# A change to a kernel

A Trainium2 kernel in raw Bass. Each change is traced through the code before it is run; then its result is given, and at the end why.

## The kernel

This version passes the check below.

~~~python
from contextlib import ExitStack
import concourse.bass as bass
from concourse import mybir
F32 = mybir.dt.float32
F32R = mybir.dt.float32r
BF16 = mybir.dt.bfloat16
I32 = mybir.dt.int32
U32 = mybir.dt.uint32
ALU = mybir.AluOpType
ACT = mybir.ActivationFunctionType
P = 128
LOG_P = 7
QUAD = 32
GROUP = P // QUAD
TILES = 2
FPB = 4
UNIT = 8
RING = 3
STAGE = 8 * P
TABLED = [6, 7, 8, 9, 20, 21, 22]
def feature_order(nemb):
    return [0] + [1 + f for f in range(nemb) if f not in TABLED] + [1 + f for f in TABLED]
def dlrm_tower(nc, dense, ids, tables, w1, b1, w2, b2, w3, out):
    B = dense.shape[0]
    NEMB = len(tables)
    NF = NEMB + 1
    order = feature_order(NEMB)
    NT = len(TABLED)
    NG = NF - NT
    H1, H2 = w1.shape[1], w2.shape[1]
    PASSES = B // (P * TILES)
    NS = P * TILES
    TG = -(-NG // FPB)
    UNITS = P // (GROUP * UNIT)
    ZC = -(-(NF - 1) // GROUP)
    ZQ = (NF - 1) - GROUP * (ZC - 1)
    C1, O1, O2 = ZC + 1, H1 // P, H2 // P
    PAIRS = NF * (NF - 1) // 2
    TC = STAGE // P
    ROWS = [tables[f].shape[0] for f in TABLED]
    ids_t = ids.rearrange("(t p) f -> t p f", p=P)
    dense_t = dense.rearrange("(t p) d -> t p d", p=P)
    out_row = out.rearrange("b a -> a b")
    def fills(mlp):
        tail = lambda *f: list(f) if mlp else []
        o = [("turn", 0, g) for g in range(TG)]
        o += [("look", 0), ("look", 1)] + tail(("l1", 0))
        o += [("look", 2), ("look", 3)] + tail(("l1", 1))
        o += [("look", 4), ("look", 5)] + tail(("l2",))
        o += [("look", t) for t in range(6, NT)]
        o += [("turn", 1, g) for g in range(TG)] + tail(("l3",))
        return o
    FIRST, STEADY = fills(False), fills(True)
    LAST = [("l1", 0), ("l1", 1), ("l2",), ("l3",)]
    assert len(STEADY) % RING == 0
    def fill_number(i, what):
        if isinstance(i, int) and i == 0:
            return FIRST.index(what)
        plan = LAST if isinstance(i, int) and i == PASSES else STEADY
        return (i - 1) * len(STEADY) + len(FIRST) + plan.index(what)
    def bank(i, what):
        if isinstance(i, int):
            return fill_number(i, what) % RING
        return (len(FIRST) + STEADY.index(what)) % RING
    with ExitStack() as ctx:
        def sb(name, shape, dt=F32):
            return ctx.enter_context(nc.sbuf_tensor(name, shape, dt))
        def psum(name, shape):
            return ctx.enter_context(nc.psum_tensor(name, shape, F32))
        def sem(name):
            return ctx.enter_context(nc.semaphore(name))
        idx = sb("idx", [P, TILES, NEMB], I32)
        emb = sb("emb", [P, TILES, NG, P])
        xt = sb("xt", [P, TILES, P, QUAD])
        ident = sb("ident", [P, P])
        row_of_int = sb("row_of_int", [P, TC], I32)
        row_of = sb("row_of", [P, TC])
        pick = sb("pick", [2 * NT, NT, P], BF16)
        ids_turned = sb("ids_turned", [2 * NT, B], BF16)
        table = sb("table", [P, NT, 2, TC, P], F32R)
        onehot = sb("onehot", [P, 2, TC, NS], F32R)
        zs = sb("zs", [P, C1, NS])
        zs_hi = sb("zs_hi", [P, C1, NS], F32R)
        zs_lo = sb("zs_lo", [P, C1, NS], F32R)
        w1_hi = sb("w1_hi", [P, C1, H1], F32R)
        w1_lo = sb("w1_lo", [P, C1, H1], F32R)
        w2_hi = sb("w2_hi", [P, O1, H2], F32R)
        w2_lo = sb("w2_lo", [P, O1, H2], F32R)
        w3s = sb("w3s", [P, O2])
        b2s = sb("b2s", [P, O2])
        h1_hi = sb("h1_hi", [P, O1, NS], F32R)
        h1_lo = sb("h1_lo", [P, O1, NS], F32R)
        h2 = sb("h2", [P, O2, NS])
        yrow = sb("yrow", [1, NS])
        ring = [psum(f"ring{r}", [P, 512]) for r in range(RING)]
        idb = psum("idb", [P, 2, NS])
        zps = [psum(f"zps{e}", [P, UNIT, P]) for e in range(2)]
        scratch = xt[:, 1, :, :].rearrange("p s f -> p (s f)")
        NB_T = B // P
        ids_all = scratch[:, 0:NB_T * NEMB].bitcast(I32).rearrange("p (t f) -> p t f", f=NEMB)
        at = NB_T * NEMB
        halves_int = scratch[:, at:at + NB_T * 2 * NT].bitcast(I32).rearrange("p (t h) -> p t h", h=2 * NT)
        at += NB_T * 2 * NT
        halves = scratch[:, at:at + NB_T * 2 * NT].rearrange("p (t h) -> p t h", h=2 * NT)
        stage = [zs[:, :, :].rearrange("p c s -> p (c s)")[:, h * STAGE:(h + 1) * STAGE] for h in range(2)]
        WPC = STAGE // H1
        PIECES = [("table", t) for t in range(NT)] + [("w2", 0)] + [("w1", c) for c in range(0, C1, WPC)]
        consts_zero = sem("consts_zero")
        consts_made = sem("consts_made")
        stage_zero = sem("stage_zero")
        stage_loaded = [sem(f"stage_loaded{h}") for h in range(2)]
        piece_hi = sem("piece_hi")
        piece_lo = sem("piece_lo")
        small_loaded = sem("small_loaded")
        ids_loaded = sem("ids_loaded")
        halves_step = sem("halves_step")
        ids_turned_full = sem("ids_turned_full")
        ids_turned_taken = sem("ids_turned_taken")
        xt_padded = sem("xt_padded")
        bias_step = sem("bias_step")
        idx_ready = [sem(f"idx_ready{k}") for k in range(TILES)]
        dense_ready = [sem(f"dense_ready{k}") for k in range(TILES)]
        tile_opened = sem("tile_opened")
        turn_done = [sem(f"turn_done{k}") for k in range(TILES)]
        gathered = [[sem(f"gathered{k}_{g}") for g in range(TG)] for k in range(TILES)]
        ring_full = sem("ring_full")
        ring_taken = sem("ring_taken")
        idb_opened = sem("idb_opened")
        idb_full = sem("idb_full")
        onehot_made = sem("onehot_made")
        onehot_used = sem("onehot_used")
        z_full = [sem(f"z_full{e}") for e in range(2)]
        z_taken = [sem(f"z_taken{e}") for e in range(2)]
        zs_hi_made = sem("zs_hi_made")
        zs_lo_made = sem("zs_lo_made")
        h1_hi_made = sem("h1_hi_made")
        h1_lo_made = sem("h1_lo_made")
        y_made = sem("y_made")
        y_written = sem("y_written")
        def turned(g):
            return range(g * FPB, min(NG, (g + 1) * FPB))
        PAIR_FILLS = -(-NT // 2)
        ZU = TILES * UNITS // 2
        def last_before(t):
            return max(x for x in range(NT) if x % 2 == t % 2)
        block = ctx.enter_context(nc.Block())
        @block.sync
        def _(sp):
            def load_tile(i, k):
                t = TILES * i + k
                sp.dma_start(idx[:, k, :], ids_t[bass.ds(t, 1), :, :].rearrange("a p f -> p (a f)")
                             ).then_inc(idx_ready[k], 16)
                sp.dma_start(emb[:, k, 0, :], dense_t[bass.ds(t, 1), :, :].rearrange("a p d -> p (a d)")
                             ).then_inc(dense_ready[k], 16)
            for k in range(TILES):
                load_tile(0, k)
            sp.dma_start(ids_all, ids.rearrange("(t p) f -> p t f", p=P)).then_inc(ids_loaded, 16)
            for n, (kind, x) in enumerate(PIECES):
                sp.wait_ge(stage_zero, 1 if kind != "w1" else 2 + x // WPC)
                if n >= 2:
                    sp.wait_ge(piece_lo, n - 1)
                loaded = stage_loaded[n % 2]
                if kind == "table":
                    full = ROWS[x] // P
                    view = stage[n % 2].rearrange("p (c d) -> p c d", d=P)
                    sp.dma_start(view[:, 0:full, :], tables[TABLED[x]][0:full * P, :].rearrange("(c p) d -> p c d", p=P)
                                 ).then_inc(loaded, 16)
                    if ROWS[x] > full * P:
                        sp.dma_start(view[0:ROWS[x] - full * P, full, :], tables[TABLED[x]][full * P:ROWS[x], :]
                                     ).then_inc(loaded, 16)
                elif kind == "w2":
                    sp.dma_start(stage[n % 2].rearrange("p (c o) -> p c o", o=H2), w2.rearrange("(c p) o -> p c o", p=P)
                                 ).then_inc(loaded, 16)
                else:
                    view = stage[n % 2].rearrange("p (c o) -> p c o", o=H1)
                    for c in range(x, x + WPC):
                        for q in range(GROUP if c < ZC - 1 else ZQ if c < ZC else 0):
                            m = 1 + q + GROUP * c
                            row = m * (m - 1) // 2
                            sp.dma_start(view[QUAD * q:QUAD * q + m, c - x, :], w1[row:row + m, :]
                                         ).then_inc(loaded, 16)
                        if c == ZC - 1:
                            sp.dma_start(view[QUAD * ZQ:QUAD * ZQ + 1, c - x, :], b1).then_inc(loaded, 16)
                        if c == ZC:
                            sp.dma_start(view[:, c - x, :], w1[PAIRS:PAIRS + P, :]).then_inc(loaded, 16)
            sp.dma_start(w3s[:], w3).then_inc(small_loaded, 16)
            sp.dma_start(b2s[:], b2).then_inc(small_loaded, 16)
            with sp.Fori(1, PASSES) as i:
                for k in range(TILES):
                    sp.wait_ge(turn_done[k], i)
                    load_tile(i, k)
        def piece_dmas(kind, x):
            if kind == "table":
                return 1 + (ROWS[x] % P > 0)
            if kind == "w2":
                return 1
            n = 0
            for c in range(x, x + WPC):
                n += GROUP if c < ZC - 1 else ZQ + 1 if c < ZC else 1
            return n
        def piece_loaded(n):
            return 16 * sum(piece_dmas(*PIECES[x]) for x in range(n % 2, n + 1, 2))
        def piece_split(kind, x):
            if kind == "table":
                return [table[:, x, h, :, :].rearrange("p c d -> p (c d)") for h in range(2)]
            if kind == "w2":
                return [w[:, :, :].rearrange("p c o -> p (c o)") for w in (w2_hi, w2_lo)]
            return [w[:, x:x + WPC, :].rearrange("p c o -> p (c o)") for w in (w1_hi, w1_lo)]
        @block.gpsimd
        def _(pool):
            def gather_tile(i, k):
                pool.wait_ge(idx_ready[k], 16 * i + 16)
                pool.sem_inc(tile_opened, 1)
                for g in range(TG):
                    for x in turned(g):
                        if x == 0:
                            continue
                        f = order[x] - 1
                        pool.indirect_dma_start(
                            emb[:, k, x, :], None, tables[f],
                            bass.IndirectOffsetOnAxis(ap=idx[:, k, f:f + 1].bitcast(U32), axis=0),
                        ).then_inc(gathered[k][g], 16)
            nc.gpsimd.memset(ident[:], 0.0).then_inc(consts_zero, 1)
            nc.gpsimd.memset(pick[:], 0.0).then_inc(consts_zero, 1)
            nc.gpsimd.iota(row_of_int[:], pattern=[[P, TC]], base=0, channel_multiplier=1).then_inc(consts_made, 1)
            pool.wait_ge(consts_zero, 2)
            nc.gpsimd.affine_select(out=ident[:], in_=ident[:], compare_op=ALU.not_equal, fill=1.0, base=0,
                                    pattern=[[-1, P]], channel_multiplier=1).then_inc(consts_made, 1)
            nc.gpsimd.affine_select(out=pick[:], in_=pick[:], compare_op=ALU.not_equal, fill=float(P), base=0,
                                    pattern=[[-1, NT], [0, P]], channel_multiplier=1).then_inc(consts_zero, 1)
            pool.wait_ge(consts_zero, 3)
            nc.gpsimd.affine_select(out=pick[:], in_=pick[:], compare_op=ALU.not_equal, fill=1.0, base=-NT,
                                    pattern=[[-1, NT], [0, P]], channel_multiplier=1).then_inc(consts_made, 1)
            for k in range(TILES):
                gather_tile(0, k)
            with pool.Fori(1, PASSES) as i:
                for k in range(TILES):
                    gather_tile(i, k)
        def take_z(eng, copy, e, i, k):
            for u in range(e, UNITS, 2):
                eng.wait_ge(z_full[e], ZU * i + (k * UNITS + u) // 2 + 1)
                s0 = k * P + u * UNIT * GROUP
                for j in range(GROUP):
                    for q in range(GROUP):
                        nch = ZC if q < ZQ else ZC - 1
                        c0 = j * NF + 1 + q
                        last = copy(
                            zs[QUAD * q:QUAD * (q + 1), 0:nch, s0 + j:s0 + GROUP * UNIT:GROUP]
                            .rearrange("p c g -> p g c"),
                            zps[e][QUAD * j:QUAD * (j + 1), :, c0:c0 + GROUP * (nch - 1) + 1:GROUP])
                last.then_inc(z_taken[e], 1)
        @block.vector
        def _(dve):
            def make_onehot(i, t):
                dve.wait_ge(idb_full, PAIR_FILLS * i + t // 2 + 1)
                if t >= 2:
                    dve.wait_ge(onehot_used, NT * i + t - 1)
                elif not (isinstance(i, int) and i == 0):
                    dve.wait_ge(onehot_used, NT * (i - 1) + last_before(t) + 1)
                nc.vector.tensor_tensor(
                    onehot[:, t % 2, :, :],
                    idb[:, t % 2, :].unsqueeze(1).to_broadcast([P, TC, NS]),
                    row_of[:].unsqueeze(2).to_broadcast([P, TC, NS]),
                    ALU.is_equal).then_inc(onehot_made, 1)
            def split_h1(i, x):
                n = 2 * (i - 1) + x + 1
                dve.wait_ge(h1_hi_made, n)
                nc.vector.scalar_tensor_tensor(
                    out=h1_lo[:, 2 * x:2 * x + 2, :].rearrange("p o s -> p (o s)"), in0=ring[bank(i, ("l1", x))][:],
                    scalar=0.0, in1=h1_hi[:, 2 * x:2 * x + 2, :].rearrange("p o s -> p (o s)").bitcast(F32),
                    op0=ALU.max, op1=ALU.subtract).then_inc(h1_lo_made, 1)
            def split_zs(i):
                dve.wait_ge(zs_hi_made, i + 1)
                nc.vector.tensor_tensor(zs_lo[:], zs[:], zs_hi[:].bitcast(F32), ALU.subtract
                                        ).then_inc(zs_lo_made, 1)
            def one_pass(i, mlp, last):
                make_onehot(i, 2)
                make_onehot(i, 3)
                if mlp:
                    split_h1(i, 0)
                make_onehot(i, 4)
                make_onehot(i, 5)
                if mlp:
                    split_h1(i, 1)
                for t in range(6, NT):
                    make_onehot(i, t)
                if not last:
                    make_onehot(i + 1, 0)
                    make_onehot(i + 1, 1)
                for k in range(TILES):
                    take_z(dve, nc.vector.tensor_copy, 0, i, k)
                split_zs(i)
            nc.vector.memset(zs[:], 0.0).then_inc(stage_zero, 1)
            dve.wait_ge(ids_loaded, 16)
            for n, f in enumerate(TABLED):
                nc.vector.tensor_scalar(halves_int[:, :, n], ids_all[:, :, f], LOG_P, None,
                                        ALU.logical_shift_right).then_inc(halves_step, 1)
                nc.vector.tensor_scalar(halves_int[:, :, NT + n], ids_all[:, :, f], P - 1, None,
                                        ALU.bitwise_and).then_inc(halves_step, 1)
            dve.wait_ge(halves_step, 2 * NT)
            nc.vector.tensor_copy(halves, halves_int).then_inc(halves_step, 1)
            dve.wait_ge(consts_made, 3)
            nc.vector.tensor_copy(row_of[:], row_of_int[:]).then_inc(halves_step, 1)
            dve.wait_ge(halves_step, 2 * NT + 2)
            for n, (kind, x) in enumerate(PIECES):
                if kind == "w1":
                    dve.wait_ge(piece_lo, n - 1)
                    nc.vector.memset(stage[n % 2], 0.0).then_inc(stage_zero, 1)
                hi, lo = piece_split(kind, x)
                dve.wait_ge(piece_hi, n + 1)
                nc.vector.tensor_tensor(lo, stage[n % 2], hi.bitcast(F32), ALU.subtract).then_inc(piece_lo, 1)
                if n == NT:
                    make_onehot(0, 0)
                    make_onehot(0, 1)
            dve.wait_ge(ids_turned_taken, 2)
            nc.vector.memset(xt[:, :, :, NF:QUAD], 0.0).then_inc(xt_padded, 1)
            dve.wait_ge(piece_lo, len(PIECES))
            nc.vector.memset(zs[QUAD * ZQ:QUAD * (ZQ + 1), ZC - 1, :], 0.0).then_inc(bias_step, 1)
            dve.wait_ge(bias_step, 1)
            nc.vector.memset(zs[QUAD * ZQ:QUAD * ZQ + 1, ZC - 1, :], 1.0).then_inc(bias_step, 1)
            one_pass(0, mlp=False, last=False)
            with dve.Fori(1, PASSES - 1) as i:
                one_pass(i, mlp=True, last=False)
            one_pass(PASSES - 1, mlp=True, last=True)
            for x in range(2):
                split_h1(PASSES, x)
        @block.scalar
        def _(act):
            def take_turn(i, k, g):
                what = ("turn", k, g)
                fs = turned(g)
                act.wait_ge(ring_full, fill_number(i, what) + 1)
                nc.scalar.copy(xt[:, k, :, fs[0]:fs[-1] + 1],
                               ring[bank(i, what)][:, 0:len(fs) * P].rearrange("p (f s) -> p s f", f=len(fs))
                               ).then_inc(ring_taken, 1)
            def take_look(i, t):
                what = ("look", t)
                act.wait_ge(ring_full, fill_number(i, what) + 1)
                nc.scalar.copy(xt[:, :, :, NG + t],
                               ring[bank(i, what)][:, 0:NS].rearrange("p (k s) -> p k s", k=TILES)
                               ).then_inc(ring_taken, 1)
            def take_l1(i, x):
                what = ("l1", x)
                act.wait_ge(ring_full, fill_number(i, what) + 1)
                nc.scalar.activation(h1_hi[:, 2 * x:2 * x + 2, :].rearrange("p o s -> p (o s)"),
                                     ring[bank(i, what)][:], ACT.Relu).then_inc(h1_hi_made, 1)
                act.wait_ge(h1_lo_made, 2 * (i - 1) + x + 1)
                act.sem_inc(ring_taken, 1)
            def take_l2(i):
                what = ("l2",)
                act.wait_ge(ring_full, fill_number(i, what) + 1)
                for o in range(O2):
                    last = nc.scalar.activation(h2[:, o, :], ring[bank(i, what)][:, o * NS:(o + 1) * NS], ACT.Relu,
                                                bias=b2s[:, o:o + 1])
                last.then_inc(ring_taken, 1)
            def take_l3(i):
                what = ("l3",)
                act.wait_ge(ring_full, fill_number(i, what) + 1)
                if not (isinstance(i, int) and i == 1):
                    act.wait_ge(y_written, 16 * (i - 1))
                nc.scalar.copy(yrow[:], ring[bank(i, what)][0:1, 0:NS]).then_inc(ring_taken, 1)
                act.wait_ge(ring_taken, fill_number(i, what) + 1)
                act.dma_start(out_row[:, bass.ds(NS * (i - 1), NS)], yrow[:]).then_inc(y_written, 16)
            def split_zs(i):
                act.wait_ge(z_taken[0], ZU * i + ZU)
                act.wait_ge(z_taken[1], ZU * i + ZU)
                if isinstance(i, int) and i == 0:
                    act.wait_ge(bias_step, 2)
                nc.scalar.copy(zs_hi[:], zs[:]).then_inc(zs_hi_made, 1)
            def one_pass(i, mlp):
                for g in range(TG):
                    take_turn(i, 0, g)
                for t in range(NT):
                    take_look(i, t)
                    if mlp and t in (1, 3):
                        take_l1(i, t // 2)
                    if mlp and t == 5:
                        take_l2(i)
                for g in range(TG):
                    take_turn(i, 1, g)
                act.wait_ge(ring_taken, fill_number(i, ("turn", 1, TG - 1)) + 1)
                nc.scalar.copy(zs[:, ZC, :].rearrange("p (k s) -> p k s", k=TILES), xt[:, :, :, 0])
                take_z(act, nc.scalar.copy, 1, i, 0)
                if mlp:
                    take_l3(i)
                take_z(act, nc.scalar.copy, 1, i, 1)
                split_zs(i)
            act.wait_ge(ids_turned_full, 1)
            for e in range(2):
                w = UNIT * P
                nc.scalar.copy(ids_turned[:, e * w:(e + 1) * w], zps[e][0:2 * NT, :, :].rearrange("p t s -> p (t s)")
                               ).then_inc(ids_turned_taken, 1)
            for n, (kind, x) in enumerate(PIECES):
                act.wait_ge(stage_loaded[n % 2], piece_loaded(n))
                nc.scalar.copy(piece_split(kind, x)[0], stage[n % 2]).then_inc(piece_hi, 1)
            act.wait_ge(small_loaded, 32)
            act.wait_ge(xt_padded, 1)
            act.wait_ge(bias_step, 2)
            one_pass(0, mlp=False)
            with act.Fori(1, PASSES) as i:
                one_pass(i, mlp=True)
            take_l1(PASSES, 0)
            take_l1(PASSES, 1)
            take_l2(PASSES)
            take_l3(PASSES)
            act.wait_ge(y_written, 16 * PASSES)
        @block.tensor
        def _(pe):
            def open_bank(i, what):
                n = fill_number(i, what)
                if not isinstance(n, int) or n >= RING:
                    pe.wait_ge(ring_taken, n - RING + 1)
                return ring[bank(i, what)]
            def turn(i, k, g):
                ps = open_bank(i, ("turn", k, g))
                n = len([x for x in turned(g) if x > 0])
                pe.wait_ge(gathered[k][g], 16 * n * i + 16 * n)
                if g == 0:
                    pe.wait_ge(dense_ready[k], 16 * i + 16)
                for x, f in enumerate(turned(g)):
                    last = nc.tensor.transpose(ps[:, x * P:(x + 1) * P], emb[:, k, f, :], ident[:])
                last.then_inc(ring_full, 1)
                if g == TG - 1:
                    pe.wait_ge(ring_full, fill_number(i, ("turn", k, g)) + 1)
                    pe.sem_inc(turn_done[k], 1)
            def broadcast_ids(i, pair):
                done = NT * i + 2 * pair
                if not isinstance(done, int) or done > 0:
                    pe.wait_ge(onehot_made, done)
                    pe.sem_inc(idb_opened, 1)
                for t in range(2 * pair, min(NT, 2 * pair + 2)):
                    last = nc.tensor.matmul(idb[:, t % 2, :], pick[:, t, :], ids_turned[:, bass.ds(i * NS, NS)],
                                            start=True, stop=True)
                last.then_inc(idb_full, 1)
            def look_up(i, t):
                ps = open_bank(i, ("look", t))
                pe.wait_ge(onehot_made, NT * i + t + 1)
                for c in range(TC):
                    kk = min(P, ROWS[t] - c * P)
                    for h in range(2):
                        last = nc.tensor.matmul(ps[:, 0:NS], table[0:kk, t, h, c, :], onehot[0:kk, t % 2, c, :],
                                                start=(c == 0 and h == 0), stop=(c == TC - 1 and h == 1))
                last.then_inc(ring_full, 1)
                pe.wait_ge(ring_full, fill_number(i, ("look", t)) + 1)
                pe.sem_inc(onehot_used, 1)
            def products(i, k):
                for u in range(UNITS):
                    e, nth = u % 2, (k * UNITS + u) // 2
                    if not (isinstance(i, int) and i == 0 and nth == 0):
                        pe.wait_ge(z_taken[e], ZU * i + nth)
                    for g in range(UNIT):
                        s = (u * UNIT + g) * GROUP
                        last = nc.tensor.matmul(
                            zps[e][:, g, 0:GROUP * NF],
                            xt[:, k, s:s + GROUP, :].rearrange("p s f -> p (s f)"),
                            xt[:, k, s:s + GROUP, 0:NF], start=True, stop=True)
                    last.then_inc(z_full[e], 1)
            def split_product(ps, w_hi, w_lo, x_hi, x_lo, first, last_one):
                nc.tensor.matmul(ps, w_hi, x_hi, start=first, stop=False)
                nc.tensor.matmul(ps, w_hi, x_lo, start=False, stop=False)
                return nc.tensor.matmul(ps, w_lo, x_hi, start=False, stop=last_one)
            def layer1(i, x):
                ps = open_bank(i, ("l1", x))
                pe.wait_ge(zs_lo_made, i)
                for o in range(2 * x, 2 * x + 2):
                    for c in range(C1):
                        kk = QUAD * (ZQ + 1) if c == ZC - 1 else P
                        cols = slice(o * P, (o + 1) * P)
                        last = split_product(ps[:, (o % 2) * NS:(o % 2 + 1) * NS], w1_hi[0:kk, c, cols],
                                             w1_lo[0:kk, c, cols], zs_hi[0:kk, c, :], zs_lo[0:kk, c, :],
                                             c == 0, c == C1 - 1)
                last.then_inc(ring_full, 1)
            def layer2(i):
                ps = open_bank(i, ("l2",))
                pe.wait_ge(h1_lo_made, 2 * i)
                for o in range(O2):
                    for c in range(O1):
                        cols = slice(o * P, (o + 1) * P)
                        last = split_product(ps[:, o * NS:(o + 1) * NS], w2_hi[:, c, cols], w2_lo[:, c, cols],
                                             h1_hi[:, c, :], h1_lo[:, c, :], c == 0, c == O1 - 1)
                last.then_inc(ring_full, 1)
            def layer3(i):
                ps = open_bank(i, ("l3",))
                pe.wait_ge(ring_taken, fill_number(i, ("l2",)) + 1)
                for c in range(O2):
                    last = nc.tensor.matmul(ps[0:1, 0:NS], w3s[:, c:c + 1], h2[:, c, :],
                                            start=(c == 0), stop=(c == O2 - 1))
                last.then_inc(ring_full, 1)
            def one_pass(i, mlp, last):
                for g in range(TG):
                    turn(i, 0, g)
                for t in range(NT):
                    if t % 2 == 1 and t + 1 < NT:
                        broadcast_ids(i, (t + 1) // 2)
                    look_up(i, t)
                    if mlp and t in (1, 3):
                        layer1(i, t // 2)
                    if mlp and t == 5:
                        layer2(i)
                if not last:
                    broadcast_ids(i + 1, 0)
                for g in range(TG):
                    turn(i, 1, g)
                pe.wait_ge(ring_taken, fill_number(i, ("turn", 1, TG - 1)) + 1)
                products(i, 0)
                if mlp:
                    layer3(i)
                products(i, 1)
            pe.wait_ge(consts_made, 3)
            pe.wait_ge(halves_step, 2 * NT + 2)
            for t in range(NB_T):
                last = nc.tensor.transpose(zps[t // UNIT][0:2 * NT, t % UNIT, :], halves[:, t, :], ident[:])
            last.then_inc(ids_turned_full, 1)
            pe.wait_ge(ids_turned_taken, 2)
            broadcast_ids(0, 0)
            one_pass(0, mlp=False, last=False)
            with pe.Fori(1, PASSES - 1) as i:
                one_pass(i, mlp=True, last=False)
            one_pass(PASSES - 1, mlp=True, last=True)
            layer1(PASSES, 0)
            layer1(PASSES, 1)
            layer2(PASSES)
            layer3(PASSES)
def kernel(**inputs):
    import numpy as np
    import concourse.bacc as bacc
    from concourse.bass_utils import run_bass_kernel_spmd
    nc = bacc.Bacc("TRN2", target_bir_lowering=False, num_devices=1)
    arrays = {}
    def dram(name, a):
        arrays[name] = np.ascontiguousarray(a)
        return nc.dram_tensor(name, arrays[name].shape, mybir.dt.from_np(arrays[name].dtype),
                              kind="ExternalInput").ap()
    ids = inputs["ids"]
    n = ids.shape[1] + 1
    order = feature_order(n - 1)
    rows = []
    for m in range(1, n):
        for a in range(m):
            lo, hi = min(order[a], order[m]), max(order[a], order[m])
            rows.append(lo * n - lo * (lo + 1) // 2 + hi - lo - 1)
    w1 = np.asarray(inputs["W_top1"])
    rows += list(range(len(rows), w1.shape[0]))
    args = dict(
        dense=dram("dense", inputs["r_dense"]), ids=dram("ids", ids),
        tables=[dram(f"tbl_{f}", inputs[f"tbl_{f}"]) for f in range(n - 1)],
        w1=dram("w1", w1[np.array(rows)]),
        b1=dram("b1", np.asarray(inputs["b_top1"]).reshape(1, -1)),
        w2=dram("w2", inputs["W_top2"]),
        b2=dram("b2", np.asarray(inputs["b_top2"]).reshape(-1, P).T),
        w3=dram("w3", np.asarray(inputs["W_top3"]).reshape(-1, P).T),
    )
    out = nc.dram_tensor("scores", (ids.shape[0], 1), F32, kind="ExternalOutput").ap()
    dlrm_tower(nc, out=out, **args)
    r = run_bass_kernel_spmd(nc, [arrays], core_ids=[0])
    return r.results[0]["scores"]
~~~

## The check

Each version is built for the chip and then run in the instruction-level simulator with its race detector on. The run must end, and the outputs must be finite and agree with the reference within bounds. A version can fail by a data race, a semaphore race, a deadlock, NaN or inf, wrong values, a read of memory that it has not written, or a refusal by the build. The simulator fills memory that was never written with NaN and refuses most reads of bytes that still belong to an earlier tile. The race detector takes semaphore waits and drains, with what follows from them, as order. Queue order serves between TensorE's matmuls and transposes, except in the row-tile case below; on another engine it does not order a compute instruction's write after an earlier compute instruction's read, whatever the distance. It also counts as data races, when nothing orders them, two engines on one PSUM bank and 32-partition quadrant, reads included; two matmuls from different row tiles of one tiling mode into one bank and quadrant; and two Pool instructions in which different Q7 cores both read or both write the same 16 partitions, the cores being counted from each operand's start partition. A wait on an engine's compute instruction covers its earlier compute instructions. Most reads of SBUF or PSUM bytes last written under another tensor's name are refused, padding included.

## Change 1, to the kernel above

~~~diff
--- before.py
+++ after.py
@@ -15,19 +15,20 @@
 TILES = 2
 FPB = 4
 UNIT = 8
+HALVES = 2
 RING = 3
 STAGE = 8 * P
 TABLED = [6, 7, 8, 9, 20, 21, 22]
 def feature_order(nemb):
     return [0] + [1 + f for f in range(nemb) if f not in TABLED] + [1 + f for f in TABLED]
-def dlrm_tower(nc, dense, ids, tables, w1, b1, w2, b2, w3, out):
+def dlrm_tower(nc, dense, ids, tables, w1, w2, b2, w3, out):
     B = dense.shape[0]
     NEMB = len(tables)
     NF = NEMB + 1
     order = feature_order(NEMB)
     NT = len(TABLED)
     NG = NF - NT
-    H1, H2 = w1.shape[1], w2.shape[1]
+    H1, H2 = w1.shape[2], w2.shape[1]
     PASSES = B // (P * TILES)
     NS = P * TILES
     TG = -(-NG // FPB)
@@ -35,21 +36,19 @@
     ZC = -(-(NF - 1) // GROUP)
     ZQ = (NF - 1) - GROUP * (ZC - 1)
     C1, O1, O2 = ZC + 1, H1 // P, H2 // P
-    PAIRS = NF * (NF - 1) // 2
     TC = STAGE // P
     ROWS = [tables[f].shape[0] for f in TABLED]
     ids_t = ids.rearrange("(t p) f -> t p f", p=P)
     dense_t = dense.rearrange("(t p) d -> t p d", p=P)
     out_row = out.rearrange("b a -> a b")
+    MLP_AFTER = {1: ("l1", 0), 3: ("l1", 1), 4: ("l2",), 5: ("l3",)}
     def fills(mlp):
-        tail = lambda *f: list(f) if mlp else []
         o = [("turn", 0, g) for g in range(TG)]
-        o += [("look", 0), ("look", 1)] + tail(("l1", 0))
-        o += [("look", 2), ("look", 3)] + tail(("l1", 1))
-        o += [("look", 4), ("look", 5)] + tail(("l2",))
-        o += [("look", t) for t in range(6, NT)]
-        o += [("turn", 1, g) for g in range(TG)] + tail(("l3",))
-        return o
+        for t in range(NT):
+            o.append(("look", t))
+            if mlp and t in MLP_AFTER:
+                o.append(MLP_AFTER[t])
+        return o + [("turn", 1, g) for g in range(TG)]
     FIRST, STEADY = fills(False), fills(True)
     LAST = [("l1", 0), ("l1", 1), ("l2",), ("l3",)]
     assert len(STEADY) % RING == 0
@@ -58,6 +57,11 @@
             return FIRST.index(what)
         plan = LAST if isinstance(i, int) and i == PASSES else STEADY
         return (i - 1) * len(STEADY) + len(FIRST) + plan.index(what)
+    def fill_before(i, what):
+        if isinstance(i, int):
+            return fill_number(i - 1, what)
+        from_end = min(len(plan) - plan.index(what) for plan in (FIRST, STEADY))
+        return fill_number(i, STEADY[0]) - from_end
     def bank(i, what):
         if isinstance(i, int):
             return fill_number(i, what) % RING
@@ -121,14 +125,12 @@
         idx_ready = [sem(f"idx_ready{k}") for k in range(TILES)]
         dense_ready = [sem(f"dense_ready{k}") for k in range(TILES)]
         tile_opened = sem("tile_opened")
-        turn_done = [sem(f"turn_done{k}") for k in range(TILES)]
         gathered = [[sem(f"gathered{k}_{g}") for g in range(TG)] for k in range(TILES)]
         ring_full = sem("ring_full")
         ring_taken = sem("ring_taken")
         idb_opened = sem("idb_opened")
         idb_full = sem("idb_full")
         onehot_made = sem("onehot_made")
-        onehot_used = sem("onehot_used")
         z_full = [sem(f"z_full{e}") for e in range(2)]
         z_taken = [sem(f"z_taken{e}") for e in range(2)]
         zs_hi_made = sem("zs_hi_made")
@@ -155,8 +157,10 @@
             for k in range(TILES):
                 load_tile(0, k)
             sp.dma_start(ids_all, ids.rearrange("(t p) f -> p t f", p=P)).then_inc(ids_loaded, 16)
+            sp.dma_start(w3s[:], w3).then_inc(small_loaded, 16)
+            sp.dma_start(b2s[:], b2).then_inc(small_loaded, 16)
             for n, (kind, x) in enumerate(PIECES):
-                sp.wait_ge(stage_zero, 1 if kind != "w1" else 2 + x // WPC)
+                sp.wait_ge(stage_zero, 1)
                 if n >= 2:
                     sp.wait_ge(piece_lo, n - 1)
                 loaded = stage_loaded[n % 2]
@@ -172,32 +176,14 @@
                     sp.dma_start(stage[n % 2].rearrange("p (c o) -> p c o", o=H2), w2.rearrange("(c p) o -> p c o", p=P)
                                  ).then_inc(loaded, 16)
                 else:
-                    view = stage[n % 2].rearrange("p (c o) -> p c o", o=H1)
-                    for c in range(x, x + WPC):
-                        for q in range(GROUP if c < ZC - 1 else ZQ if c < ZC else 0):
-                            m = 1 + q + GROUP * c
-                            row = m * (m - 1) // 2
-                            sp.dma_start(view[QUAD * q:QUAD * q + m, c - x, :], w1[row:row + m, :]
-                                         ).then_inc(loaded, 16)
-                        if c == ZC - 1:
-                            sp.dma_start(view[QUAD * ZQ:QUAD * ZQ + 1, c - x, :], b1).then_inc(loaded, 16)
-                        if c == ZC:
-                            sp.dma_start(view[:, c - x, :], w1[PAIRS:PAIRS + P, :]).then_inc(loaded, 16)
-            sp.dma_start(w3s[:], w3).then_inc(small_loaded, 16)
-            sp.dma_start(b2s[:], b2).then_inc(small_loaded, 16)
+                    sp.dma_start(stage[n % 2].rearrange("p (c o) -> p c o", o=H1), w1[:, x:x + WPC, :]
+                                 ).then_inc(loaded, 16)
             with sp.Fori(1, PASSES) as i:
                 for k in range(TILES):
-                    sp.wait_ge(turn_done[k], i)
+                    sp.wait_ge(ring_full, fill_before(i, ("turn", k, TG - 1)) + 1)
                     load_tile(i, k)
         def piece_dmas(kind, x):
-            if kind == "table":
-                return 1 + (ROWS[x] % P > 0)
-            if kind == "w2":
-                return 1
-            n = 0
-            for c in range(x, x + WPC):
-                n += GROUP if c < ZC - 1 else ZQ + 1 if c < ZC else 1
-            return n
+            return 2 if kind == "table" and ROWS[x] % P else 1
         def piece_loaded(n):
             return 16 * sum(piece_dmas(*PIECES[x]) for x in range(n % 2, n + 1, 2))
         def piece_split(kind, x):
@@ -254,9 +240,9 @@
             def make_onehot(i, t):
                 dve.wait_ge(idb_full, PAIR_FILLS * i + t // 2 + 1)
                 if t >= 2:
-                    dve.wait_ge(onehot_used, NT * i + t - 1)
+                    dve.wait_ge(ring_full, fill_number(i, ("look", t - 2)) + 1)
                 elif not (isinstance(i, int) and i == 0):
-                    dve.wait_ge(onehot_used, NT * (i - 1) + last_before(t) + 1)
+                    dve.wait_ge(ring_full, fill_before(i, ("look", last_before(t))) + 1)
                 nc.vector.tensor_tensor(
                     onehot[:, t % 2, :, :],
                     idb[:, t % 2, :].unsqueeze(1).to_broadcast([P, TC, NS]),
@@ -270,26 +256,34 @@
                     scalar=0.0, in1=h1_hi[:, 2 * x:2 * x + 2, :].rearrange("p o s -> p (o s)").bitcast(F32),
                     op0=ALU.max, op1=ALU.subtract).then_inc(h1_lo_made, 1)
             def split_zs(i):
-                dve.wait_ge(zs_hi_made, i + 1)
-                nc.vector.tensor_tensor(zs_lo[:], zs[:], zs_hi[:].bitcast(F32), ALU.subtract
-                                        ).then_inc(zs_lo_made, 1)
+                for h in range(HALVES):
+                    cs = slice(h * C1 // HALVES, (h + 1) * C1 // HALVES)
+                    dve.wait_ge(zs_hi_made, HALVES * (i - 1) + h + 1)
+                    nc.vector.tensor_tensor(zs_lo[:, cs, :], zs[:, cs, :], zs_hi[:, cs, :].bitcast(F32), ALU.subtract
+                                            ).then_inc(zs_lo_made, 1)
+            def piece_to_lo(n):
+                hi, lo = piece_split(*PIECES[n])
+                dve.wait_ge(piece_hi, n + 1)
+                nc.vector.tensor_tensor(lo, stage[n % 2], hi.bitcast(F32), ALU.subtract).then_inc(piece_lo, 1)
             def one_pass(i, mlp, last):
-                make_onehot(i, 2)
-                make_onehot(i, 3)
                 if mlp:
-                    split_h1(i, 0)
-                make_onehot(i, 4)
-                make_onehot(i, 5)
-                if mlp:
-                    split_h1(i, 1)
-                for t in range(6, NT):
+                    split_zs(i)
+                for t in range(2, NT):
                     make_onehot(i, t)
+                    if mlp and t - 1 in MLP_AFTER and t - 1 < 4:
+                        split_h1(i, MLP_AFTER[t - 1][1])
+                    if not mlp and NT + t - 2 < len(PIECES):
+                        piece_to_lo(NT + t - 2)
                 if not last:
                     make_onehot(i + 1, 0)
                     make_onehot(i + 1, 1)
+                if not mlp:
+                    dve.wait_ge(piece_lo, len(PIECES))
+                    nc.vector.memset(zs[QUAD * ZQ:QUAD * (ZQ + 1), ZC - 1, :], 0.0).then_inc(bias_step, 1)
+                    dve.wait_ge(bias_step, 1)
+                    nc.vector.memset(zs[QUAD * ZQ:QUAD * ZQ + 1, ZC - 1, :], 1.0).then_inc(bias_step, 1)
                 for k in range(TILES):
                     take_z(dve, nc.vector.tensor_copy, 0, i, k)
-                split_zs(i)
             nc.vector.memset(zs[:], 0.0).then_inc(stage_zero, 1)
             dve.wait_ge(ids_loaded, 16)
             for n, f in enumerate(TABLED):
@@ -302,26 +296,18 @@
             dve.wait_ge(consts_made, 3)
             nc.vector.tensor_copy(row_of[:], row_of_int[:]).then_inc(halves_step, 1)
             dve.wait_ge(halves_step, 2 * NT + 2)
-            for n, (kind, x) in enumerate(PIECES):
-                if kind == "w1":
-                    dve.wait_ge(piece_lo, n - 1)
-                    nc.vector.memset(stage[n % 2], 0.0).then_inc(stage_zero, 1)
-                hi, lo = piece_split(kind, x)
-                dve.wait_ge(piece_hi, n + 1)
-                nc.vector.tensor_tensor(lo, stage[n % 2], hi.bitcast(F32), ALU.subtract).then_inc(piece_lo, 1)
-                if n == NT:
+            for n in range(NT):
+                piece_to_lo(n)
+                if n == 1:
                     make_onehot(0, 0)
                     make_onehot(0, 1)
             dve.wait_ge(ids_turned_taken, 2)
             nc.vector.memset(xt[:, :, :, NF:QUAD], 0.0).then_inc(xt_padded, 1)
-            dve.wait_ge(piece_lo, len(PIECES))
-            nc.vector.memset(zs[QUAD * ZQ:QUAD * (ZQ + 1), ZC - 1, :], 0.0).then_inc(bias_step, 1)
-            dve.wait_ge(bias_step, 1)
-            nc.vector.memset(zs[QUAD * ZQ:QUAD * ZQ + 1, ZC - 1, :], 1.0).then_inc(bias_step, 1)
             one_pass(0, mlp=False, last=False)
             with dve.Fori(1, PASSES - 1) as i:
                 one_pass(i, mlp=True, last=False)
             one_pass(PASSES - 1, mlp=True, last=True)
+            split_zs(PASSES)
             for x in range(2):
                 split_h1(PASSES, x)
         @block.scalar
@@ -362,47 +348,56 @@
                 act.wait_ge(ring_taken, fill_number(i, what) + 1)
                 act.dma_start(out_row[:, bass.ds(NS * (i - 1), NS)], yrow[:]).then_inc(y_written, 16)
             def split_zs(i):
-                act.wait_ge(z_taken[0], ZU * i + ZU)
-                act.wait_ge(z_taken[1], ZU * i + ZU)
-                if isinstance(i, int) and i == 0:
-                    act.wait_ge(bias_step, 2)
-                nc.scalar.copy(zs_hi[:], zs[:]).then_inc(zs_hi_made, 1)
+                act.wait_ge(z_taken[0], ZU * i)
+                act.wait_ge(z_taken[1], ZU * i)
+                for h in range(HALVES):
+                    cs = slice(h * C1 // HALVES, (h + 1) * C1 // HALVES)
+                    nc.scalar.copy(zs_hi[:, cs, :], zs[:, cs, :]).then_inc(zs_hi_made, 1)
+            def piece_to_hi(n):
+                act.wait_ge(stage_loaded[n % 2], piece_loaded(n))
+                nc.scalar.copy(piece_split(*PIECES[n])[0], stage[n % 2]).then_inc(piece_hi, 1)
+            def take_mlp(i, what):
+                if what[0] == "l1":
+                    take_l1(i, what[1])
+                elif what[0] == "l2":
+                    take_l2(i)
+                else:
+                    take_l3(i)
             def one_pass(i, mlp):
                 for g in range(TG):
                     take_turn(i, 0, g)
+                if mlp:
+                    split_zs(i)
                 for t in range(NT):
                     take_look(i, t)
-                    if mlp and t in (1, 3):
-                        take_l1(i, t // 2)
-                    if mlp and t == 5:
-                        take_l2(i)
+                    if mlp and t in MLP_AFTER:
+                        take_mlp(i, MLP_AFTER[t])
+                    if not mlp and NT + t < len(PIECES):
+                        piece_to_hi(NT + t)
                 for g in range(TG):
                     take_turn(i, 1, g)
+                if not mlp:
+                    act.wait_ge(piece_lo, len(PIECES))
+                    act.wait_ge(bias_step, 2)
                 act.wait_ge(ring_taken, fill_number(i, ("turn", 1, TG - 1)) + 1)
                 nc.scalar.copy(zs[:, ZC, :].rearrange("p (k s) -> p k s", k=TILES), xt[:, :, :, 0])
-                take_z(act, nc.scalar.copy, 1, i, 0)
-                if mlp:
-                    take_l3(i)
-                take_z(act, nc.scalar.copy, 1, i, 1)
-                split_zs(i)
+                for k in range(TILES):
+                    take_z(act, nc.scalar.copy, 1, i, k)
             act.wait_ge(ids_turned_full, 1)
             for e in range(2):
                 w = UNIT * P
                 nc.scalar.copy(ids_turned[:, e * w:(e + 1) * w], zps[e][0:2 * NT, :, :].rearrange("p t s -> p (t s)")
                                ).then_inc(ids_turned_taken, 1)
-            for n, (kind, x) in enumerate(PIECES):
-                act.wait_ge(stage_loaded[n % 2], piece_loaded(n))
-                nc.scalar.copy(piece_split(kind, x)[0], stage[n % 2]).then_inc(piece_hi, 1)
+            for n in range(NT):
+                piece_to_hi(n)
             act.wait_ge(small_loaded, 32)
             act.wait_ge(xt_padded, 1)
-            act.wait_ge(bias_step, 2)
             one_pass(0, mlp=False)
             with act.Fori(1, PASSES) as i:
                 one_pass(i, mlp=True)
-            take_l1(PASSES, 0)
-            take_l1(PASSES, 1)
-            take_l2(PASSES)
-            take_l3(PASSES)
+            split_zs(PASSES)
+            for what in LAST:
+                take_mlp(PASSES, what)
             act.wait_ge(y_written, 16 * PASSES)
         @block.tensor
         def _(pe):
@@ -420,9 +415,6 @@
                 for x, f in enumerate(turned(g)):
                     last = nc.tensor.transpose(ps[:, x * P:(x + 1) * P], emb[:, k, f, :], ident[:])
                 last.then_inc(ring_full, 1)
-                if g == TG - 1:
-                    pe.wait_ge(ring_full, fill_number(i, ("turn", k, g)) + 1)
-                    pe.sem_inc(turn_done[k], 1)
             def broadcast_ids(i, pair):
                 done = NT * i + 2 * pair
                 if not isinstance(done, int) or done > 0:
@@ -441,8 +433,6 @@
                         last = nc.tensor.matmul(ps[:, 0:NS], table[0:kk, t, h, c, :], onehot[0:kk, t % 2, c, :],
                                                 start=(c == 0 and h == 0), stop=(c == TC - 1 and h == 1))
                 last.then_inc(ring_full, 1)
-                pe.wait_ge(ring_full, fill_number(i, ("look", t)) + 1)
-                pe.sem_inc(onehot_used, 1)
             def products(i, k):
                 for u in range(UNITS):
                     e, nth = u % 2, (k * UNITS + u) // 2
@@ -461,9 +451,10 @@
                 return nc.tensor.matmul(ps, w_lo, x_hi, start=False, stop=last_one)
             def layer1(i, x):
                 ps = open_bank(i, ("l1", x))
-                pe.wait_ge(zs_lo_made, i)
                 for o in range(2 * x, 2 * x + 2):
                     for c in range(C1):
+                        if c % (C1 // HALVES) == 0 and o == 0:
+                            pe.wait_ge(zs_lo_made, HALVES * (i - 1) + c // (C1 // HALVES) + 1)
                         kk = QUAD * (ZQ + 1) if c == ZC - 1 else P
                         cols = slice(o * P, (o + 1) * P)
                         last = split_product(ps[:, (o % 2) * NS:(o % 2 + 1) * NS], w1_hi[0:kk, c, cols],
@@ -486,6 +477,13 @@
                     last = nc.tensor.matmul(ps[0:1, 0:NS], w3s[:, c:c + 1], h2[:, c, :],
                                             start=(c == 0), stop=(c == O2 - 1))
                 last.then_inc(ring_full, 1)
+            def layer(i, what):
+                if what[0] == "l1":
+                    layer1(i, what[1])
+                elif what[0] == "l2":
+                    layer2(i)
+                else:
+                    layer3(i)
             def one_pass(i, mlp, last):
                 for g in range(TG):
                     turn(i, 0, g)
@@ -493,19 +491,15 @@
                     if t % 2 == 1 and t + 1 < NT:
                         broadcast_ids(i, (t + 1) // 2)
                     look_up(i, t)
-                    if mlp and t in (1, 3):
-                        layer1(i, t // 2)
-                    if mlp and t == 5:
-                        layer2(i)
+                    if mlp and t in MLP_AFTER:
+                        layer(i, MLP_AFTER[t])
                 if not last:
                     broadcast_ids(i + 1, 0)
                 for g in range(TG):
                     turn(i, 1, g)
                 pe.wait_ge(ring_taken, fill_number(i, ("turn", 1, TG - 1)) + 1)
-                products(i, 0)
-                if mlp:
-                    layer3(i)
-                products(i, 1)
+                for k in range(TILES):
+                    products(i, k)
             pe.wait_ge(consts_made, 3)
             pe.wait_ge(halves_step, 2 * NT + 2)
             for t in range(NB_T):
@@ -517,10 +511,8 @@
             with pe.Fori(1, PASSES - 1) as i:
                 one_pass(i, mlp=True, last=False)
             one_pass(PASSES - 1, mlp=True, last=True)
-            layer1(PASSES, 0)
-            layer1(PASSES, 1)
-            layer2(PASSES)
-            layer3(PASSES)
+            for what in LAST:
+                layer(PASSES, what)
 def kernel(**inputs):
     import numpy as np
     import concourse.bacc as bacc
@@ -534,18 +526,21 @@
     ids = inputs["ids"]
     n = ids.shape[1] + 1
     order = feature_order(n - 1)
-    rows = []
+    w1 = np.asarray(inputs["W_top1"])
+    pairs = n * (n - 1) // 2
+    chunks = -(-(n - 1) // GROUP)
+    w1_chunks = np.zeros((P, chunks + 1, w1.shape[1]), w1.dtype)
     for m in range(1, n):
+        c, q = (m - 1) // GROUP, (m - 1) % GROUP
         for a in range(m):
             lo, hi = min(order[a], order[m]), max(order[a], order[m])
-            rows.append(lo * n - lo * (lo + 1) // 2 + hi - lo - 1)
-    w1 = np.asarray(inputs["W_top1"])
-    rows += list(range(len(rows), w1.shape[0]))
+            w1_chunks[QUAD * q + a, c] = w1[lo * n - lo * (lo + 1) // 2 + hi - lo - 1]
+    w1_chunks[QUAD * (q + 1), c] = np.asarray(inputs["b_top1"])
+    w1_chunks[:, chunks] = w1[pairs:]
     args = dict(
         dense=dram("dense", inputs["r_dense"]), ids=dram("ids", ids),
         tables=[dram(f"tbl_{f}", inputs[f"tbl_{f}"]) for f in range(n - 1)],
-        w1=dram("w1", w1[np.array(rows)]),
-        b1=dram("b1", np.asarray(inputs["b_top1"]).reshape(1, -1)),
+        w1=dram("w1", w1_chunks),
         w2=dram("w2", inputs["W_top2"]),
         b2=dram("b2", np.asarray(inputs["b_top2"]).reshape(-1, P).T),
         w3=dram("w3", np.asarray(inputs["W_top3"]).reshape(-1, P).T),
~~~

### Trace

1. Diff, in order.
- Header: `HALVES = 2`; `b1` goes; `w1` becomes three-dimensional; `H1 = w1.shape[2]`.
- `MLP_AFTER` and `fills`: new order of fills over the three `ring` banks.
- `fill_before`: number of a fill one pass earlier.
- Semaphores `turn_done` and `onehot_used` go; `ring_full` serves both.
- sync: small loads move forward; each w1 piece is one DMA; tile reloads wait on `ring_full`.
- vector: `split_zs` in halves, moved into the next pass; pieces 7 on moved into pass 0; bias memsets moved there too.
- scalar: the same moves; `take_mlp`.
- tensor: `layer1` waits per half; `layer3` moves before look 6; two self-waits go.
- Host: `w1_chunks` built with bias and zeros.

2. Constants. The diff does not print the shapes. With 26 tables: NF=27, NT=7, NG=20, TG=5, ZC=7, ZQ=2, C1=8. Two `zps` buffers of 8 transposes hold `NB_T`=16 tiles, hence PASSES=8, NS=256. H1=512 and H2=256 fit the ring and stage uses (WPC=2). PIECES is 7+1+4=12.

3. Fill numbering. FIRST has 17: turn0 0-4, looks 5-11, turn1 12-16. STEADY has 21: turn0 0-4, look0 5, look1 6, l1/0 7, look2 8, look3 9, l1/1 10, look4 11, l2 12, look5 13, l3 14, look6 15, turn1 16-20. 21%3=0, so `(len(FIRST)+index)%RING` agrees with the integer form. PE and ACT issue exactly this order, with `t in MLP_AFTER` on both. LAST starts at 7*21+17=164, and PE, ACT and DVE all take its banks with i=PASSES as an integer. Closes.

4. Does `fill_before` ever wait too early? Symbolic look6: min(17-11, 21-15)=6, exact. look5: min(7, 8)=7; in a steady pass this is index 14, one past look5, so later and safe. `make_onehot(i+1,0)` has already waited for look6, so the delay cannot close a cycle. Turn(0,4): min(13, 17)=13, which is index 8 (look2) in a steady pass, again later than the turn; PE reaches look2 of pass i-1 without data of pass i. Turn(1,4): 1 in both. Every increment of `ring_full` is by PE, whose matmuls complete in program order as the Trainium skill's TensorE page states, so a count names one prefix. Closes.

5. Tile reload. The old `turn_done` followed group 4's transposes; `ring_full` now follows them too. PE waited `gathered[k][g]` for every g before, so Pool's reads of `idx` are over, and Pool's next gathers wait `idx_ready`. Order holds for `idx`, the dense slice and the gathered slices.

6. Tables before use. `make_onehot(0,0)` and (0,1) now come at n==1. look0 and look1 read tables 0 and 1 only; `piece_to_lo(0)` and (1) precede these onehots on DVE and each waited `piece_hi`. A wait on the onehot covers them. onehot 2 comes after all seven. Does DVE's early `idb_full` wait block? PE needs `halves_step` and `ids_turned_taken`; ACT does the latter before any piece. No cycle.

7. Pass 0 pieces. ACT runs piece 7+t after look t, for t=0..4; DVE runs 5+t after onehot t, for t=2..6: both 7..11. Piece 9's load needs `piece_lo`>=8, i.e. DVE after onehot 2, which needs look0 only. onehot 3 needs look1 and pair 1; look3 follows. Piece 10's load needs 9 (piece 8, after onehot 3); piece 11's needs 10 (piece 9, after onehot 4). onehot 6 needs look4, and ACT's piece 11 follows look4. All progress. Stage bytes: each w1 DMA fills the whole [128,2,512] half, so the dropped memsets leave nothing unwritten; `stage_zero`>=1 suffices. `piece_dmas` gives 1 for w1, matching.

8. Stage to `zs`. DVE waits `piece_lo`>=12 before the bias memsets; ACT waits the same plus `bias_step`>=2 before its first `zs` write. Each `piece_lo` followed its `piece_hi`, so ACT's stage reads are over. The bias quad 64:96 of chunk 6 is not touched by `take_z` (q=2 has six chunks). DVE reaches the memsets after `make_onehot(1,1)`; PE broadcasts for pass 1 before turn 1, so no cycle with ACT's wait.

9. Does losing the end-of-pass `z_taken` wait expose ACT's read of `xt[:, :, :, 0]` to `take_turn(i+1,0,0)`? ACT queue order does not serve. But PE in `products(i)` waits `z_taken[1]`>=4i+1 and on to 4i+3; those increments are by ACT copies after that read. PE's next turn then raises `ring_full`, on which `take_turn` waits. Ordered. PE's own reads of `xt` in products precede that same transpose, so they are covered too.

10. `split_zs(i)`. ACT waits both `z_taken`>=4i: four units per side per pass, matching, and the ACT side covers the dense copy into chunk 7. zs_hi counts 2(i-1)+1 and +2 match DVE's waits, i=1..8 on both engines. Slices are 0:4 and 4:8; PE waits at c=0 and c=4 of o=0, reaching 2(i-1)+2, which serves all later o.

11. Write-after-read around it. zs_hi and zs_lo against layer1(i-1): ACT passed `ring_full` of l1/1; DVE passed `h1_hi_made` of it. zs_hi against DVE's earlier read: PE's `zs_lo_made` wait lies in between. `zs` rewritten by ACT in pass i: `take_l1` waited ring_full, after both `zs_lo_made`. `zs` rewritten by DVE over its own read: `split_h1(i,0)` waits `h1_hi_made`, downstream of `zs_lo_made`. All ordered.

12. Steady-pass deadlock test. look0-1 use onehots made earlier; l1/0 needs split_zs, which needs only turn0 and the last `z_taken`. onehot 2 needs look0; split_h1(0) needs l1/0, issued before look2. onehot 3 needs look1; pair 2 at t=3 needs onehot 3. onehot 4 needs look2 and pair 2; split_h1(1) follows, needing l1/1, issued before look4. layer2 needs h1_lo_made 2i, after onehot 4. Pair 3 needs onehot 5, which needs look3. layer3 needs l2's take; ACT takes look4, l2, look5, l3 in that order. look6 needs onehot 6, after look4. broadcast(i+1,0) needs all seven. No cycle.

13. h1 and h2 buffers. `take_l1(i,0)` writes h1_hi after ring_full of l2(i-1); `take_l2` writes h2 after ring_full of l3(i-1). `yrow` waits `y_written` 16(i-1), zero at i=1. Holds.

14. Host values. Final m=26 gives c=6, q=1; bias at row 64, chunk 6, where `zs` holds 1.0. Rows a>=m are zero weights against finite products, and kk=96 on chunk 6 excludes quad 3. `w1[pairs:]` fills chunk 7. Values stand.

15. Weighing. No fault was found. Riskiest is ACT's `take_turn` overwriting `xt` after the unsignalled dense copy; `pe.wait_ge(z_taken[e], ZU * i + nth)` closes it through `ring_full`. Remaining doubt is in unprinted shapes. The forecast is a pass.

Verdict before the run: it passes the check (chance of passing: 88 in 100).

### Result

The version passed the check.

## Why change 1 passed

A near version deadlocked:

~~~text
DeadlockException: Deadlock detected!
simulate(): machine quiescent with 5 timeline(s) still parked — deadlock:
  Core 0: SP waits for DVE, DVE waits for PE, PE waits for ACT, ACT waits for SP.
  The program has branches, so an instruction said to be still to come may never run.
  Core 0: SP is stuck at I-91 (DMACopy, kernel.py:178): piece_lo (Sem106) is 7 and must be >= 8. DVE I-451 (TensorTensor, kernel.py:268) would add 1, but comes 2 instructions after I-448, where DVE is stuck; 4 more instructions would add to it.
[cut]
~~~

From that version to this one:

~~~diff
--- before.py
+++ after.py
@@ -37,5 +37,4 @@
     ZQ = (NF - 1) - GROUP * (ZC - 1)
     C1, O1, O2 = ZC + 1, H1 // P, H2 // P
-    PAIRS = NF * (NF - 1) // 2
     TC = STAGE // P
     ROWS = [tables[f].shape[0] for f in TABLED]
@@ -159,4 +158,6 @@
                 load_tile(0, k)
             sp.dma_start(ids_all, ids.rearrange("(t p) f -> p t f", p=P)).then_inc(ids_loaded, 16)
+            sp.dma_start(w3s[:], w3).then_inc(small_loaded, 16)
+            sp.dma_start(b2s[:], b2).then_inc(small_loaded, 16)
             for n, (kind, x) in enumerate(PIECES):
                 sp.wait_ge(stage_zero, 1)
@@ -178,6 +179,4 @@
                     sp.dma_start(stage[n % 2].rearrange("p (c o) -> p c o", o=H1), w1[:, x:x + WPC, :]
                                  ).then_inc(loaded, 16)
-            sp.dma_start(w3s[:], w3).then_inc(small_loaded, 16)
-            sp.dma_start(b2s[:], b2).then_inc(small_loaded, 16)
             with sp.Fori(1, PASSES) as i:
                 for k in range(TILES):
~~~

It holds because SP starts the two small loads, `sp.dma_start(w3s[:], w3)` and `sp.dma_start(b2s[:], b2)`, before the loop over `PIECES`. ACT runs `act.wait_ge(small_loaded, 32)` before `one_pass(0, mlp=False)`. Change 1 moves pieces 7 to 11 into that pass, so nothing ACT waits for ahead of it may lie behind those pieces.

The near version issued both loads after the loop. SP needs `piece_lo` >= 8 before loading piece 9. The eighth increment is `piece_to_lo(7)`, which follows `make_onehot(0, 2)` on DVE, and that waits for look 0 on `ring_full`. PE cannot get there: fill 3 already needs `ring_taken` >= 1, which ACT gives in `take_turn`, behind its `small_loaded` wait. SP never reaches the loads.

The message matches: `piece_lo` is 7 and must be >= 8, with the cycle SP, DVE, PE, ACT, SP. The printed part names no wait at I-448; `make_onehot(0, 2)` is likely.

The deciding rule comes from the code: an engine waits in its own program order. Before the change, DVE split every piece before `one_pass`, so the pieces drained without ACT's pass and the late small loads were reached.

On a chip. No chip run of this version is shown, and a pass in the simulator leaves that open.

The trace in hindsight. The forecast was right, but no step follows `small_loaded`. Step 1 notes "small loads move forward", and step 7 concludes "All progress" without the wait that precedes ACT's pass 0; its counts for pieces 9 to 11 are right.

Step 7 is false in "onehot 2, which needs look0 only": `make_onehot(0, 2)` also waits `idb_full` >= 2, from pair 1, which PE issues after look 0. No cycle follows from it.

Step 2 assumes 26 tables and other unprinted shapes. The message supports 12 pieces: 7 done, 1 named, 4 more. Step 15's riskiest place, `xt`, is closed correctly, but it is not where the near version broke.

To carry over. When work moves from a prologue into a pass, list every wait an engine makes before that pass and check that each awaited DMA is issued ahead of any wait on work the pass does.
